# A change to a kernel

A Trainium2 kernel in Tile. Each change is traced through the code before it is run; then its result is given, and at the end why.

## The inputs

From the reference program:

~~~python
kernel_name = 'mk_conv_attn_hybrid_d2_conv_nchw256_8f0463'
~~~

The reference program's inputs, by name, type and shape:

~~~text
x: float32 [8, 256, 32, 32]
L0_conv_q_w: float32 [256, 256]
L0_conv_kv_w: float32 [512, 256]
L0_conv_proj_w: float32 [256, 256]
L0_conv_proj_b: float32 [256]
L0_conv_norm_w: float32 [256]
L0_conv_norm_b: float32 [256]
L0_conv_global_tokens: float32 [256]
L0_conv_ln1_w: float32 [1]
L0_conv_ln1_b: float32 [1]
L0_conv_gqk_w: float32 [512, 256]
L0_conv_gqk_b: float32 [512]
L0_conv_dconv_w: float32 [4, 256, 1, 3, 3]
L0_conv_dconv_b: float32 [4, 256]
L1_attn_Wq: float32 [256, 256]
L1_attn_bq: float32 [256]
L1_attn_Wk: float32 [256, 256]
L1_attn_bk: float32 [256]
L1_attn_Wv: float32 [256, 256]
L1_attn_bv: float32 [256]
L1_ffn_Wr: float32 [256, 8]
L1_ffn_br: float32 [8]
L1_ffn_W1: float32 [8, 256, 256]
L1_ffn_b1: float32 [8, 256]
L1_ffn_g1: float32 [8, 256]
L1_ffn_be1: float32 [8, 256]
L1_ffn_m1: float32 [8, 256]
L1_ffn_v1: float32 [8, 256]
L1_ffn_W2: float32 [8, 256, 256]
L1_ffn_b2: float32 [8, 256]
L1_ffn_g2: float32 [8, 256]
L1_ffn_be2: float32 [8, 256]
L1_ffn_m2: float32 [8, 256]
L1_ffn_v2: float32 [8, 256]
L1_ffn_Wo: float32 [8, 256, 256]
L1_ffn_bo: float32 [8, 256]
~~~

## The kernel

This version passes the check below. Parts that the changes do not touch are left out, as marked.

~~~python
from contextlib import ExitStack
from functools import partial
import concourse.bass as bass
import concourse.tile as tile
from concourse import mybir
from concourse._compat import with_exitstack
F32 = mybir.dt.float32
I32 = mybir.dt.int32
AF = mybir.ActivationFunctionType
ALU = mybir.AluOpType
AX = mybir.AxisListType
PSUM = bass.MemoryType.PSUM
DRAM = bass.MemoryType.DRAM
P = 128
C = 256
HW = 1024
HEADS = 8
DH = 32
SIDES = (32, 16, 11, 5)
OFFS = (0, 1024, 1280, 1401)
NK = 1426
NKC = 12
NE = 8
SCALE0 = DH ** -0.5
SCALE1 = C ** -0.5
PACE = 2.8
# ... lines 27 to 32 stand in the diff
K_ID, K_GRP, K_HEAD, K_ONE, K_I32, K_SEL, K_S11, K_S5, K_END = 0, 128, 256, 384, 512, 544, 560, 681, 706
V_NW, V_NB, V_PB, V_GLO, V_GB, V_LW, V_LB, V_DW, V_DB, V_END = 0, 2, 4, 6, 8, 12, 13, 14, 86, 94
class Kit:
# ... lines 36 to 38 left out
    def tile(self, pool, shape, tag, bufs=None):
# ... lines 40 to 45 left out
    def layernorm(self, src, dst, n, eps, work, psum, affine=None):
        nc = self.nc
        for s0 in range(0, n, 512):
            w = min(512, n - s0)
            a, d = src[:, :, s0 : s0 + w], dst[:, :, s0 : s0 + w]
            mean = self.tile(psum, [P, 512], "sm")
# ... lines 52 to 61 left out
            var = self.tile(psum, [P, 512], "sm")
            for i, (t, tw) in enumerate(tiles):
# ... lines 64 to 86 left out
            rb = self.tile(psum, [P, 512], "sm")
# ... lines 88 to 105 left out
def chain(*gens):
    for g in gens:
        yield from g
def layer0_general(tc, kit, nb, x, t1, consts, consts8, vecs, q_t, kv_t, proj_t, gqk_t):
    nc = tc.nc
    T = kit.tile
    with ExitStack() as ctx:
        wp = ctx.enter_context(tc.tile_pool(name="w0", bufs=1))
        work = ctx.enter_context(tc.tile_pool(name="work0", bufs=1))
        psum = ctx.enter_context(tc.tile_pool(name="psum0", bufs=2, space=PSUM))
# ... lines 116 to 139 left out
        def db(c, s):
            return vec[:, V_DB + c * 4 + s : V_DB + c * 4 + s + 1]
        mid = T(wp, [P, 8], "mid")
# ... lines 143 to 200 left out
        def prepare_keys(b):
# ... lines 202 to 266 left out
            acc = ks[b] = T(work, [P, 2, NK], "acc", bufs=3)
# ... lines 268 to 270 left out
        def prepare_values(b):
            acc = vs[b] = T(work, [P, 2, NK], "acc", bufs=3)
# ... lines 273 to 275 left out
        def transpose_values(b):
            acc = vs.pop(b)
            for i in range(0, NKC, 2):
# ... lines 279 to 286 left out
                for group in whole:
                    w, g = group[0][1], len(group)
                    src = ps[:w, u * C : (u + g) * C].rearrange("p (a j d) -> p a j d", j=2, d=DH)
                    dst = vext[:w, i + u : i + u + g].rearrange("p u a s d -> p (u a) s d")
# ... lines 291 to 293 left out
        def global_token(b):
# ... lines 295 to 316 left out
            pt = T(work, [P, NKC * 8], "gpt")
# ... lines 318 to 364 left out
            wv = T(work, [P, 4], "wv")
# ... lines 366 to 393 left out
            bd = T(work, [P, 2, P], "bd")
# ... lines 395 to 407 left out
            bdt = T(work, [P, 2, P], "bdt")
# ... lines 409 to 426 left out
        def project_queries(n):
# ... lines 428 to 430 left out
            for half in range(2):
                sl = slice(half * 512, half * 512 + 512)
# ... lines 433 to 441 left out
        def row_maxima(n):
            qa, ka = qaug[n], kaug[n % 3]
            mx = T(work, [P, 2, 8, 2], "mx")
            for qt in range(8):
# ... lines 446 to 448 left out
                for s in range(2):
                    sl = slice(s * 512, s * 512 + 512)
# ... lines 451 to 467 left out
        def attend(n, background, steps):
            pair = n % 4
            qa, ka = qaug.pop(n), kaug[n % 3]
            av = T(work, [P, HW], "av")
            for half in range(2):
                sl = slice(half * 512, half * 512 + 512)
                pv = T(psum, [P, 512], "pv")
                late = None
                def values(kc, w, pt):
                    for j in range(2):
                        nc.tensor.matmul(
                            pv[64 * j : 64 * j + 64, :],
                            lhsT=vext[:w, kc, pair, j : j + 2, :].rearrange("p s d -> p (s d)"),
                            rhs=pt[:w, j, :],
                            start=kc == 0,
                            stop=kc == NKC - 1,
                        )
                for kc, (k0, w) in enumerate(KEY_CHUNKS):
# ... lines 486 to 491 left out
                    pt = T(work, [P, 2, 512], "pt", bufs=3)
# ... lines 493 to 495 left out
                    late = kc, w, pt
# ... lines 497 to 500 left out
        def finish(n, av):
            b, pair = divmod(n, 4)
            if pair == 0:
                atts[b] = T(work, [P, 2, HW], "att")
            if pair % 2 == 0:
                atts[b, "q"] = T(work, [P, 8, 4, DH], "attq")
            aq = atts[b, "q"]
            ps = T(psum, [P, 8, 4, DH], "sc")
            for qt in range(8):
                nc.tensor.transpose(
                    ps[:, qt].rearrange("p s d -> p (s d)"), av[:, qt * P : (qt + 1) * P], ident
                )
            r = T(work, [P, 8, 2], "attr")
            nc.vector.reciprocal(r, ps[:, :, 1:3, 0])
            a0 = 2 * (pair % 2)
            nc.vector.tensor_tensor(
                aq[:, :, a0 : a0 + 2, :], ps[:, :, 0::3, :], r.unsqueeze(3).to_broadcast([P, 8, 2, DH]), ALU.mult
            )
            if pair % 2:
                ps = T(psum, [P, HW], "sc")
                for qt in range(8):
                    nc.tensor.transpose(
                        ps[:, qt * P : (qt + 1) * P], aq[:, qt].rearrange("p s d -> p (s d)"), ident
                    )
                nc.scalar.copy(atts[b][:, pair // 2, :], ps)
            if pair < 3:
                return
            att, mt, xt = atts[b], mts.pop(b), xs.pop(b)
            for m in range(2):
                ps = T(psum, [P, HW], "sc")
                for half in range(2):
                    sl = slice(half * 512, half * 512 + 512)
                    for c in range(2):
                        nc.tensor.matmul(
                            ps[:, sl],
                            lhsT=mt[:, c, m * P : (m + 1) * P],
                            rhs=att[:, c, sl],
                            start=c == 0,
                            stop=c == 1,
                        )
                nc.vector.scalar_tensor_tensor(
                    xt[:, m, :], ps, vec[:, V_PB + m : V_PB + m + 1], xt[:, m, :], ALU.add, ALU.add
                )
            nc.gpsimd.dma_start(t1[b], xt)
            if b + 2 < nb:
                xs[b + 2] = load_x(b + 2)
        steps = 3
# ... lines 548 to 553 left out
        done = None
        background = None
        for n in range(4 * nb):
# ... lines 557 to 565 left out
            if done is not None:
                finish(*done)
            if pair == 0:
                ahead = (prepare_keys(b + 1),) if b + 1 < nb else ()
                background = chain(global_token(b), *ahead)
            elif pair == 2:
                background = prepare_values(b + 1) if b + 1 < nb else chain()
            done = n, attend(n, background, steps)
            if pair % 2:
                advance(background, 10**6)
        finish(*done)
class Flow:
# ... lines 578 to 587 left out
    def __init__(self, tc, kit):
        nc = tc.nc
        self.tc, self.kit = tc, kit
        self.now = dict.fromkeys(("PE", "DVE", "ACT", "POOL", "SP"), 0.0)
        self.last = {}
        self.ready, self.read, self.writer, self.rings = {}, {}, {}, {}
        self.pe = self.Engine(self, "PE", nc.tensor)
        self.ve = self.Engine(self, "DVE", nc.vector)
        self.act = self.Engine(self, "ACT", nc.scalar)
# ... lines 597 to 603 stand in the diff
        self.ready[t.name] = self.end(ring[-bufs]) if len(ring) >= bufs else 0.0
        ring.append(t.name)
        return t
    def end(self, name):
        return max(self.ready.get(name, 0.0), self.read.get(name, 0.0))
    def free(self, tag, bufs=1):
        ring = self.rings.get(tag, [])
        return self.end(ring[-bufs]) if len(ring) >= bufs else 0.0
    def cost(self, engine, op, out, ins):
# ... lines 613 to 621 left out
        if engine == "PE":
# ... lines 623 to 626 left out
        psum = any(i.space == PSUM for i in ins)
        if engine == "ACT":
            return 0.2 + 0.00087 * n
        if engine == "POOL":
            if n <= 64 and op == "tensor_tensor":
                return 0.3 + 0.17 * n if n <= NKC else 0.3
# ... lines 633 to 638 left out
    def note(self, engine, op, ins, args, kwargs):
        aps = [a for a in (*args, *kwargs.values()) if hasattr(a, "tensor") or hasattr(a, "space")]
        out = kwargs.get("out", args[0] if args else aps[0])
        srcs = [a for a in aps if a is not out]
        prev = self.last.get(engine)
        if prev is not None:
# ... lines 645 to 650 left out
        self.last[engine] = ins.ins.name
        start = self.now[engine]
        names = [self.key(a) for a in srcs]
        o = self.key(out)
        for n in (*names, o):
# ... lines 656 to 661 stand in the diff
        self.writer[o] = engine
        for n in names:
            self.read[n] = max(self.read.get(n, 0.0), end + lag)
# ... lines 665 to 667 left out
    def spawn(self, gen, rank):
        thread = [gen, next(gen, None), rank]
        if thread[1] is not None:
            at = next((i for i, t in enumerate(self.threads) if t[2] > rank), len(self.threads))
            self.threads.insert(at, thread)
        return thread
    def runnable(self, need):
        engine, tiles, tag = need
        if engine is None:
            return tiles()
        at = max([self.ready.get(self.key(t), 0.0) for t in tiles], default=0.0)
        pe = self.now["PE"]
        if tag is not None:
            at = max(at, self.free(tag, BUFS[tag]))
        if engine == "PE":
            return not self.closed and self.credit > 0 and at + MARGIN <= pe
        return max(at, self.now[engine]) <= pe + AHEAD[engine]
    def resume(self, thread):
        pe = self.now["PE"]
        thread[1] = next(thread[0], None)
        if thread[1] is None:
            self.threads = [t for t in self.threads if t is not thread]
        self.credit -= self.now["PE"] - pe
    def step(self, pace=None):
        self.closed = pace is None
# ... lines 693 to 699 left out
    def finish(self, rank):
        while any(t[2] <= rank for t in self.threads):
            self.credit, self.closed = 1.0, False
            ready = [t for t in self.threads if self.runnable(t[1])]
            self.resume((ready or [t for t in self.threads if t[1][0] is not None])[0])
def attention(tc, kit, nb, x, t1, t2, hn, bounds, vecs, q_t, kv_t, proj_t, gqk_t, wqk, wqkv, vecs1, w1_d, w1c, gate_d, wrc):
    nc = tc.nc
    f = Flow(tc, kit)
    with ExitStack() as ctx:
        wp = ctx.enter_context(tc.tile_pool(name="w0", bufs=1))
        work = ctx.enter_context(tc.tile_pool(name="work0", bufs=1))
        psum = ctx.enter_context(tc.tile_pool(name="psum0", bufs=1, space=PSUM))
        def T(pool, shape, tag, bufs=1):
            return f.tile(pool, shape, tag, bufs=bufs)
        def small():
            return T(psum, [P, 512], "sm", bufs=2)
        def load_x(b):
            xp = T(work, [P, 2, NK], "xp")
            f.sp.dma_start(xp[:, :, 0:HW], x[b].rearrange("(k p) n -> p k n", p=P))
            return xp
        xs = {0: load_x(0)}
        def weight(src, tag, width, pool=wp):
            w = T(pool, [P, 2, width], tag)
            nc.scalar.dma_start(w, src.rearrange("(k p) f -> p k f", p=P))
# ... lines 724 to 739 left out
        def db(c, s):
            return vec[:, V_DB + c * 4 + s : V_DB + c * 4 + s + 1]
        mid = T(wp, [P, 8], "mid")
        f.ve.tensor_scalar(
            mid, vec[:, V_DW : V_DW + 72].rearrange("p (a t) -> p a t", t=9)[:, :, 4], 1.0, None, ALU.add
        )
# ... lines 746 to 751 stand in the diff
        def mix():
            y = T(wp, [P, 2], "gy")
            f.ve.tensor_copy(y, vec[:, V_LB : V_LB + 1].to_broadcast([P, 2]))
            fx = T(wp, [P, 2], "gf")
            f.act.activation(fx, y, AF.Gelu)
            yield pe(fx, tag="sm")
# ... lines 758 to 768 left out
            wv = T(wp, [P, 4], "gwv")
            f.ve.tensor_tensor(wv, ps[:, 0:4], vec[:, V_GB : V_GB + 4], ALU.add)
            f.ve.tensor_scalar(wv[:, 0:2], wv[:, 0:2], SCALE0, None, ALU.mult)
            wk = T(wp, [P, 2, DH], "wk")
            f.ve.tensor_tensor(
                wk,
                con[:, None, K_I32 : K_I32 + DH].to_broadcast([P, 2, DH]),
                wv[:, 2:4].unsqueeze(2).to_broadcast([P, 2, DH]),
                ALU.mult,
            )
            yield pe(wk, tag="sm")
# ... lines 780 to 783 left out
            f.ve.tensor_tensor(
                wa,
                ps[:, :64].rearrange("p (c w) -> p c w", c=2),
                wv[:, 0:2].unsqueeze(2).to_broadcast([P, 2, DH]),
# ... lines 788 to 791 left out
            f.ve.tensor_tensor(wa, wa, r.unsqueeze(2).to_broadcast([P, 2, DH]), ALU.subtract)
            yield act(wa)
            f.act.activation(wa, wa, AF.Exp)
            yield ve(wa)
            rs = T(wp, [P, 2], "wars")
# ... lines 797 to 803 stand in the diff
                    head.rearrange("p (h w) -> p h w", h=4),
                    wa[:, c : c + 1, :].to_broadcast([P, 4, DH]),
                    ALU.mult,
                )
            yield pe(bd, tag="sm")
            ps = small()
# ... lines 810 to 816 stand in the diff
            for c in range(2):
                f.pe.matmul(
                    ps[:, c * C : (c + 1) * C], lhsT=bdt[:, c, :], rhs=pjw[:, c, :], start=True, stop=True
                )
            yield ve(ps)
            raw = T(work, [P, 2, C], "s")
            f.ve.tensor_copy(raw, ps.rearrange("p (c q) -> p c q", c=2))
            for c in range(2):
                f.ve.tensor_scalar(mt[:, c, :], raw[:, c, :], vec[:, V_NW + c : V_NW + c + 1], None, ALU.mult)
            yield pe(raw, tag="sm")
            ps = small()
            for m in range(2):
                for c in range(2):
                    f.pe.matmul(
                        ps[:, m : m + 1],
                        lhsT=raw[:, c, m * P : (m + 1) * P],
# ... lines 833 to 837 left out
            f.ve.tensor_tensor(bias, ps[:, 0:2], vec[:, V_PB : V_PB + 2], ALU.add)
        ks, qs, vts = {}, {}, {}
        def pe(*tiles, tag=None):
            return "PE", tiles, tag
        def ve(*tiles):
            return "DVE", tiles, None
        def act(*tiles, tag=None):
            return "ACT", tiles, tag
        def pool(*tiles):
            return "POOL", tiles, None
        def until(cond):
            return None, cond, None
# ... lines 850 to 857 stand in the diff
                    for k in range(2):
                        f.pe.matmul(
                            ps[:, :w],
                            lhsT=kvw[:, k, m * P : (m + 1) * P],
                            rhs=xp[:, k, s0 : s0 + w],
                            start=k == 0,
# ... lines 864 to 882 stand in the diff
                yield until(lambda: len(todo) > m)
                c, p, acc = todo[m]
                for s, n in enumerate(SIDES):
                    o = OFFS[s]
                    pin = p[:, o : o + n * n].rearrange("p (h w) -> p h w", h=n)
                    pout = acc[:, o : o + n * n].rearrange("p (h w) -> p h w", h=n)
                    for tap in range(9):
                        dy, dx = tap // 3 - 1, tap % 3 - 1
                        if tap == 4:
                            continue
                        y0, y1, x0, x1 = max(0, -dy), n - max(0, dy), max(0, -dx), n - max(0, dx)
                        o_ap = pout[:, y0:y1, x0:x1]
                        yield ve(p, acc)
                        f.ve.scalar_tensor_tensor(
                            o_ap, pin[:, y0 + dy : y1 + dy, x0 + dx : x1 + dx], dw(c, s, tap), o_ap, ALU.mult, ALU.add
                        )
                done.append(acc)
        def statistics(st, n, eps, mean=None):
            var = T(work, [P, n], f"var{n}")
            dev = T(work, [P, n], f"dev{n}")
            if mean is not None:
# ... lines 904 to 911 left out
        def by_tokens(accs, dst, k0):
# ... lines 913 to 943 left out
        def prepare(b, todo, done, freed):
# ... lines 945 to 1009 left out
            for c in range(2):
                yield until(lambda: c == 0 or turn[0] >= 2 * b - 1)
                q = qs[b, c] = T(work, [P, HW], "q", bufs=3)
                for half in range(2):
                    sl = slice(half * 512, half * 512 + 512)
                    yield pe(xp, tag="sm")
                    ps = small()
                    for k in range(2):
                        f.pe.matmul(
                            ps,
                            lhsT=qw[:, k, c].rearrange("p j d -> p (j d)"),
                            rhs=xp[:, k, sl],
# ... lines 1022 to 1024 left out
                    f.act.activation(q[:, sl], ps, AF.Copy, scale=vec[:, V_NW + c : V_NW + c + 1])
        def keys_and_values(b, done, freed):
            yield until(lambda: len(done) == 2)
            vts[b] = []
            for k0 in range(0, NKC, 4):
                vt = T(work, [P, 4, C], "vt", bufs=6)
                yield from by_tokens(done[:2], vt, k0)
                vts[b].append(vt)
            freed.append(True)
            yield until(lambda: len(done) == 4)
            for k0 in range(0, NKC, 4):
                kt = T(work, [P, 4, C], "kt")
                yield from by_tokens(done[2:], kt, k0)
                s0, w = KEY_SLICES[k0 // 4]
                for c in range(2):
                    if k0 == 0:
                        yield until(lambda: c == 0 or turn[0] >= 2 * b - 1)
                        ks[b, c] = T(work, [P, NK], "kn", bufs=3)
                    yield pe(kt, tag="sm")
                    ps = small()
                    for u, (_, tw) in enumerate(KEY_CHUNKS[k0 : k0 + 4]):
                        f.pe.transpose(ps[:, u * P : u * P + tw], kt[:tw, u, c * P : (c + 1) * P], ident[:tw, :tw])
# ... lines 1047 to 1090 stand in the diff
                    sl = slice(half * 512, half * 512 + 512)
                    yield pe(atts[b, 0], atts[b, 1], tag="sm")
                    ps = small()
                    for c in range(2):
                        f.pe.matmul(
                            ps, lhsT=mt[:, c, m * P : (m + 1) * P], rhs=atts[b, c][:, sl], start=c == 0, stop=c == 1
                        )
                    yield ve(ps, t)
# ... lines 1099 to 1104 stand in the diff
            for g in range(0, tiles, 2):
                yield pe(src, tag="sm")
                ps = small()
                for u in range(2):
                    for c in range(2):
                        o = u * C + c * P
                        f.pe.transpose(ps[:, o : o + P], src[:, c, (g + u) * P : (g + u + 1) * P], ident)
# ... lines 1112 to 1116 left out
            for g in range(0, tiles, 4):
# ... lines 1118 to 1120 left out
                f.pool.tensor_tensor(
                    diag,
                    ident[:, None, :].to_broadcast([P, m, P]),
                    r[:, g : g + m].unsqueeze(2).to_broadcast([P, m, P]),
                    ALU.mult,
                )
                yield pe(diag, tag="sm")
                rb = small()
                f.pe.matmul(
                    rb[:, : m * P], lhsT=kit.ones, rhs=diag.rearrange("p t q -> p (t q)"), start=True, stop=True
                )
# ... lines 1132 to 1141 stand in the diff
                v = T(work, [P, 8, C], "v")
                for g in range(4):
                    yield pe(t, tag="sm")
                    ps = small()
                    for u in range(2):
                        tok = slice((2 * g + u) * P, (2 * g + u + 1) * P)
                        for k in range(2):
                            f.pe.matmul(
                                ps[:, u * C : (u + 1) * C], lhsT=t[:, k, tok], rhs=wv[:, k, :], start=k == 0, stop=k == 1
                            )
                    f.act.activation(v[:, 2 * g : 2 * g + 2, :], ps.rearrange("p (u c) -> p u c", u=2), AF.Copy)
                for n in range(4):
                    q = slice(n * C, n * C + C)
                    if n % 2 == 0:
                        y = T(work, [P, 2, 512], "y")
                        for m in range(2):
                            yield pe(t, tag="sm")
                            ps = small()
                            for k in range(2):
                                f.pe.matmul(
                                    ps,
                                    lhsT=gw[:, k, m * P : (m + 1) * P],
                                    rhs=t[:, k, n * C : n * C + 512],
                                    start=k == 0,
# ... lines 1166 to 1174 stand in the diff
                            kc = 2 * g + u
                            for k in range(2):
                                f.pe.matmul(
                                    ps[:, u * C : (u + 1) * C],
                                    lhsT=t[:, k, kc * P : (kc + 1) * P],
                                    rhs=y[:, k, n % 2 * C : n % 2 * C + C],
# ... lines 1181 to 1189 stand in the diff
            for i in range(4 * nb):
                yield until(lambda: len(probabilities) > i)
# ... lines 1192 to 1222 stand in the diff
                    o, ps.rearrange("p (m q) -> p m q", m=2), rec[:, None, :].to_broadcast([P, 2, C]), ALU.mult
                )
                for m in range(2):
                    f.ve.scalar_tensor_tensor(o[:, m, :], o[:, m, :], gb[:, m : m + 1], res[:, m, :], ALU.add, ALU.add)
                f.sp.dma_start(t2[b][:, :, q], o)
# ... lines 1228 to 1234 stand in the diff
                for k in range(2):
                    f.pe.matmul(
                        ps[:, m * width : (m + 1) * width],
                        lhsT=cm[:, k, m * P : (m + 1) * P],
                        rhs=src[:, k, :],
                        start=k == 0,
                        stop=k == 1,
                    )
# ... lines 1243 to 1252 stand in the diff
                for m in range(2):
                    f.ve.tensor_scalar(
                        cm[:, k, m * P : (m + 1) * P], ident, float(k == m), 1.0 / C, ALU.mult, ALU.subtract
                    )
            yield pe(raw, tag="sm")
            ps = small()
            for m in range(2):
                for k in range(2):
                    f.pe.matmul(
                        ps[:, m * C : (m + 1) * C],
                        lhsT=raw[:, k, m * P : (m + 1) * P],
                        rhs=raw[:, k, C:],
                        start=k == 0,
# ... lines 1266 to 1274 stand in the diff
            f.ve.tensor_scalar(gm, gm, 1.0 / C, None, ALU.mult)
            for k in range(2):
                f.ve.tensor_scalar(gw[:, k, :], gw[:, k, :], gm[:, k : k + 1], None, ALU.subtract)
            yield pe(bqkv, tag="sm")
            ps = small()
            for m in range(2):
                for k in range(2):
                    f.pe.matmul(
                        ps[:, m : m + 1],
                        lhsT=raw[:, k, C + m * P : C + (m + 1) * P],
                        rhs=bqkv[:, k : k + 1],
                        start=k == 0,
                        stop=k == 1,
                    )
# ... lines 1289 to 1348 stand in the diff
    with ExitStack() as ctx:
        wp = ctx.enter_context(tc.tile_pool(name="w1", bufs=1))
        work = ctx.enter_context(tc.tile_pool(name="work1", bufs=1))
        psum = ctx.enter_context(tc.tile_pool(name="psum1", bufs=2, space=PSUM))
        def load(b):
            t = T(work, [P, 2, HW], "t", bufs=2)
# ... lines 1355 to 1359 left out
        bias = T(wp, [P, 6], "bqkv")
        nc.scalar.dma_start(bias, vecs1)
        hs = {}
        def before(b):
            h = hs[b] = T(work, [P, 2, HW], "h")
            yield from kit.layernorm(ts[b], h, HW, 1e-5, work, psum)
        def after(b):
            h = T(work, [P, 2, HW], "hn")
            yield from kit.layernorm(ts[b], h, HW, 1e-5, work, psum)
            nc.gpsimd.dma_start(hn[b], h)
            nc.gpsimd.dma_start(t2[b], ts.pop(b))
            if b + 2 < nb:
# ... lines 1372 to 1374 left out
        if nb > 1:
            ts[1] = load(1)
        for b in range(nb):
            h, t = hs.pop(b), ts[b]
# ... lines 1379 to 1381 left out
            for i, dst in enumerate((q, k)):
                for m in range(2):
                    ps = T(psum, [P, HW], "sc")
                    o = i * C + m * P
                    for half in range(2):
                        sl = slice(half * 512, half * 512 + 512)
# ... lines 1388 to 1407 left out
            def probabilities(qt):
                ps = T(psum, [P, HW], "sc")
                for half in range(2):
                    sl = slice(half * 512, half * 512 + 512)
# ... lines 1412 to 1449 left out
            late = None
            for qt in range(8):
                ahead = probabilities(qt + 1) if qt < 7 else None
                if qt % 2 == 0:
                    pt = T(work, [P, 8, C], "pt", bufs=2)
                transposed(qt, p, pt)
                if late is not None:
                    output(*late)
                    late = None
                if qt % 2:
                    late = qt // 2, pt
# ... lines 1461 to 1465 left out
def experts(tc, kit, nb, t2, hn, w1c, w2_d, wo_d, vecs2, bo_d, gate_d, wrc, consts8, out):
    nc = tc.nc
    T = kit.tile
    with ExitStack() as ctx:
        wp = ctx.enter_context(tc.tile_pool(name="w2", bufs=1))
        work = ctx.enter_context(tc.tile_pool(name="work2", bufs=2))
        psum = ctx.enter_context(tc.tile_pool(name="psum2", bufs=2, space=PSUM))
# ... lines 1473 to 1482 left out
        raw = T(wp, [P, 10, 2 * NE], "raw")
# ... lines 1484 to 1498 left out
        wr = T(wp, [P, 2 * NE], "wr")
# ... lines 1500 to 1528 left out
        def first(i):
            tile_i, e, b, sl = where(i)
# ... lines 1531 to 1536 left out
        def second(i):
            _, e, _, sl = where(i)
            h = h2s[i] = T(work, [P, 2, 512], "h2", bufs=10)
            layer(h, w2, e, h1s.pop(i), 2, 3)
        def gated(i):
            _, e, _, sl = where(i)
            h = h2s[i]
            nc.vector.tensor_tensor(h, h, gb[:, e : e + 1, sl].to_broadcast([P, 2, 512]), ALU.mult)
        def third(i):
            tile_i, e, b, sl = where(i)
# ... lines 1547 to 1569 left out
        total = 2 * nb * NE
# ... lines 1571 to 1581 left out
        ps = T(psum, [P, 8, NE], "sc")
# ... lines 1583 to 1601 left out
        ps = T(psum, [P, HW], "sc")
# ... lines 1603 to 1607 left out
        for e in range(NE):
            ps = T(psum, [P, HW], "sc")
            for half in range(2):
                sl = slice(half * 512, half * 512 + 512)
# ... lines 1612 to 1646 left out
):
    nc = tc.nc
    nb = x.shape[0]
    kit = Kit(nc)
    T = kit.tile
    cpool = ctx.enter_context(tc.tile_pool(name="const", bufs=1))
    dram = ctx.enter_context(tc.tile_pool(name="dram", bufs=1, space=DRAM))
    con = kit.con = T(cpool, [P, K_END], "con")
    nc.scalar.dma_start(con, consts)
    kit.ident = con[:, K_ID : K_ID + P]
    kit.ones = con[:, K_ONE : K_ONE + P]
    kit.inv = T(cpool, [P, P], "inv")
    nc.vector.memset(kit.inv, 1.0 / C)
    kit.mhalf = T(cpool, [P, 1], "mhalf")
    nc.vector.memset(kit.mhalf, -0.5)
# ... lines 1662 to 1668 stand in the diff
    flag = T(cpool, [P, 1], "flag")
    check(tc, kit, bounds, flag)
    last = partial(experts, tc, kit, nb, t2, hn, w1c, w2_d, wo_d, vecs2, bo_d, gate_d, wrc, consts8, out)
    last()
    bad = nc.values_load(flag[0:1, 0:1].bitcast(I32), min_val=0, max_val=0x7FFFFFFF)
    with tc.If(bad > 0):
        layer0_general(tc, kit, nb, x, t1, consts, consts8, vecs0, q_t, kv_t, proj_t, gqk_t)
        layer1_general(tc, kit, nb, t1, t2, hn, wqkv, vecs1)
        last()
def check(tc, kit, bounds, flag):
    nc = tc.nc
    T = kit.tile
    with tc.tile_pool(name="chk", bufs=1) as work, tc.tile_pool(name="pchk", bufs=1, space=PSUM) as psum:
        tot = T(work, [P, 2], "tot")
        for i, t in enumerate(bounds):
            nc.vector.tensor_reduce(tot[:, i : i + 1], t, AX.X, ALU.add)
        nc.vector.tensor_scalar(tot, tot, LIMIT, None, ALU.is_le)
        ps = T(psum, [P, 2], "chk")
        nc.tensor.matmul(ps, lhsT=kit.ones, rhs=tot, start=True, stop=True)
# ... lines 1688 to 1710 left out
def _layout(i):
# ... lines 1712 to 1715 left out
    def wide(v):
# ... lines 1717 to 1731 left out
    wr = np.asarray(i["L1_ffn_Wr"]).reshape(2, P, NE).transpose(1, 0, 2).reshape(P, 2 * NE)
# ... lines 1733 to 1753 left out
def kernel(**inputs):
# ... lines 1755 to 1758 left out
    for name, a in _layout(inputs).items():
        arrays[f"in_{name}_dram"] = a
        args.append(nc.dram_tensor(f"in_{name}_dram", a.shape, mybir.dt.from_np(a.dtype), kind="ExternalInput").ap())
    nb = arrays["in_x_dram"].shape[0]
    args.append(nc.dram_tensor("out_0_dram", (nb, C, HW), F32, kind="ExternalOutput").ap())
# ... lines 1764 to 1767 left out
~~~

## The check

Each version is built for the chip and then run in the instruction-level simulator with its race detector on. The run must end, and the outputs must be finite and agree with the reference within bounds. A version can fail by a data race, a semaphore race, a deadlock, NaN or inf, wrong values, a read of memory that it has not written, or a refusal by the build. The simulator fills memory that was never written with NaN and refuses most reads of bytes that still belong to an earlier tile. Tile gives a tile its slot at its first write; tiles of one tag take their slots in the order in which the code first writes them, while other ready work may be reordered; a deadlock over slots is found when the kernel is built.

## Change 1, to the kernel above

~~~diff
--- before.py
+++ after.py
@@ -27,6 +27,8 @@
 MARGIN = 1.5
 AHEAD = {"DVE": 6.0, "ACT": 1.0, "POOL": 4.0, "SP": 10.0}
 BUFS = {"sm": 2}
+GROUP = 4
+NBOUND = 64
 LIMIT = 1e12
 KEY_CHUNKS = [(i * P, min(P, NK - i * P)) for i in range(NKC)]
 KEY_SLICES = [(0, 512), (512, 512), (1024, 402)]
@@ -597,7 +599,7 @@
         self.pool = self.Engine(self, "POOL", nc.gpsimd)
         self.sp = self.Engine(self, "SP", nc.sync)
         self.threads = []
-        self.credit = 0.0
+        self.credit, self.port = 0.0, 0.0
     def tile(self, pool, shape, tag, bufs=1):
         t = self.kit.tile(pool, shape, tag, bufs=bufs)
         ring = self.rings.setdefault(tag, [])
@@ -656,6 +658,10 @@
             if self.writer.get(n) != engine:
                 start = max(start, self.ready.get(n, 0.0))
         cost = self.cost(engine, op, out, srcs)
+        wide = [a for a in srcs if a.space != PSUM and a.free_size() > 4]
+        if engine == "POOL" or engine == "DVE" and wide and (len(wide) > 1 or op in ("tensor_scalar", "tensor_copy")):
+            start = max(start, self.port)
+            self.port = start + cost
         self.now[engine] = end = start + cost
         lag = 3.0 if "dma" in op else 0.15
         self.ready[o] = max(self.ready.get(o, 0.0), end + lag)
@@ -746,6 +752,7 @@
         hi, lo = bounds
         for t in bounds:
             f.pool.memset(t, 0.0)
+        column = iter(range(NBOUND))
         def rstd(out, var, eps, scale=1.0):
             f.ve.tensor_scalar(out, var, scale, eps, ALU.mult, ALU.add)
             f.pool.tensor_tensor(out, out, kit.mhalf[: out.shape[0], 0:1].to_broadcast(out.shape), ALU.pow)
@@ -797,7 +804,7 @@
             f.ve.tensor_reduce(rs, wa, AX.X, ALU.add)
             f.ve.reciprocal(rs, rs)
             f.ve.tensor_tensor(wa, wa, rs.unsqueeze(2).to_broadcast([P, 2, DH]), ALU.mult)
-            bd = T(wp, [P, 2, P], "bd")
+            bd = T(work, [P, 2, P], "rec1")
             for c in range(2):
                 f.ve.tensor_tensor(
                     bd[:, c, :].rearrange("p (h w) -> p h w", h=4),
@@ -810,7 +817,7 @@
             for c in range(2):
                 f.pe.transpose(ps[:, c * P : (c + 1) * P], bd[:, c, :], ident)
             yield ve(ps)
-            bdt = T(wp, [P, 2, P], "bdt")
+            bdt = T(work, [P, 2, P], "junk")
             f.ve.tensor_copy(bdt, ps[:, :C].rearrange("p (c q) -> p c q", c=2))
             yield pe(bdt, tag="sm")
             ps = small()
@@ -850,8 +857,9 @@
         def maps(xp, todo, done, freed):
             for m in (2, 3, 0, 1):
                 c = m % 2
-                yield until(lambda: len(done) >= len(todo) - 1)
+                yield until(lambda: len(done) >= len(todo) - 1 and len(todo) < 2 + 2 * len(freed))
                 p = T(work, [P, NK], "p", bufs=2)
+                acc = T(work, [P, NK], "acc", bufs=2)
                 for s0, w in KEY_SLICES:
                     yield pe(xp, tag="sm")
                     ps = small()
@@ -864,19 +872,16 @@
                             stop=k == 1,
                         )
                     f.act.activation(p[:, s0 : s0 + w], ps[:, :w], AF.Copy)
-                yield until(lambda: len(todo) < 2 + 2 * len(freed))
-                yield pool(p)
-                acc = T(work, [P, NK], "acc", bufs=2)
-                for s, n in enumerate(SIDES):
-                    o = OFFS[s]
-                    f.pool.tensor_scalar(
-                        acc[:, o : o + n * n],
-                        p[:, o : o + n * n],
-                        mid[:, c * 4 + s : c * 4 + s + 1],
-                        db(c, s),
-                        ALU.mult,
-                        ALU.add,
-                    )
+                    for s, n in enumerate(SIDES):
+                        a, z = max(OFFS[s], s0), min(OFFS[s] + n * n, s0 + w)
+                        if a < z:
+                            f.act.activation(
+                                acc[:, a:z],
+                                ps[:, a - s0 : z - s0],
+                                AF.Identity,
+                                bias=db(c, s),
+                                scale=mid[:, c * 4 + s : c * 4 + s + 1],
+                            )
                 todo.append((c, p, acc))
         def convolve(todo, done):
             for m in range(4):
@@ -1047,44 +1052,55 @@
                     f.act.activation(ks[b, c][:, s0 : s0 + w], ps[:, :w], AF.Copy)
         def ahead(b):
             todo, done, freed = [], [], []
-            f.spawn(keys_and_values(b, done, freed), 1)
-            f.spawn(convolve(todo, done), 2)
-            f.spawn(prepare(b, todo, done, freed), 3)
+            f.spawn(keys_and_values(b, done, freed), 2)
+            f.spawn(convolve(todo, done), 3)
+            f.spawn(prepare(b, todo, done, freed), 4)
         def scores(b, c, sl, kc):
             k0, w = KEY_CHUNKS[kc]
             t = T(psum, [P, 4, 512], "sc")
             for j in range(4):
                 r = slice(DH * j, DH * j + DH)
                 f.pe.matmul(t[:w, j, :], lhsT=ks[b, c][r, k0 : k0 + w], rhs=qs[b, c][r, sl], start=True, stop=True)
-            pt = T(work, [P, 4, 512], "pt", bufs=2)
+            pt = T(work, [P, 4, 512], "pt", bufs=3)
             f.act.activation(pt[:w], t[:w], AF.Exp, scale=SCALE0)
             return pt
         def values(b, c, kc, pt, pv):
             w = KEY_CHUNKS[kc][1]
-            for what in range(2):
-                for j in range(4):
-                    h = 4 * c + j
-                    lhsT = kit.ones[:w, :DH] if what else vts[b][kc // 4][:w, kc % 4, h * DH : (h + 1) * DH]
-                    f.pe.matmul(
-                        pv[DH * j : DH * j + DH, what, :],
-                        lhsT=lhsT,
-                        rhs=pt[:w, j, :],
-                        start=kc == 0,
-                        stop=kc == NKC - 1,
-                    )
-        def normalise(b, c, sl, av):
+            for j in range(4):
+                h = 4 * c + j
+                f.pe.matmul(
+                    pv[DH * j : DH * j + DH, :],
+                    lhsT=vts[b][kc // 4][:w, kc % 4, h * DH : (h + 1) * DH],
+                    rhs=pt[:w, j, :],
+                    start=kc == 0,
+                    stop=kc == NKC - 1,
+                )
+        def add(kc, pts, s):
+            w = KEY_CHUNKS[kc][1]
+            if kc % GROUP == 1:
+                f.ve.tensor_tensor(s, pts[kc - 1], pts[kc], ALU.add)
+            elif kc % GROUP:
+                f.ve.tensor_tensor(s[:w], s[:w], pts[kc][:w], ALU.add)
+        def sums(kc, s, total):
+            for j in range(4):
+                f.pe.matmul(
+                    total[DH * j : DH * j + DH, :],
+                    lhsT=kit.ones[:, :DH],
+                    rhs=s[:, j, :],
+                    start=kc == GROUP - 1,
+                    stop=kc == NKC - 1,
+                )
+        def normalise(b, c, sl, av, n):
             yield ve(av)
             rec = T(work, [P, 512], "rec")
             f.ve.reciprocal(rec, av[:, 1, :])
             yield pool(rec)
             f.pool.tensor_tensor(atts[b, c][:, sl], av[:, 0, :], rec, ALU.mult)
-            for o in (0, C):
-                f.pool.tensor_tensor(hi, hi, av[:, 1, o : o + C], ALU.add)
-            for o in (0, C):
-                f.pool.tensor_tensor(lo, lo, rec[:, o : o + C], ALU.add)
+            yield act(rec)
+            f.act.activation(av[:, 1, :], rec, AF.Copy, accum_out=lo[:, n : n + 1])
         def project(b):
-            yield until(lambda: scored[0] >= b - 1)
-            t = T(work, [P, 2, HW], "t", bufs=2)
+            yield until(lambda: scored[0] >= b)
+            t = T(work, [P, 2, HW], "t")
             f.sp.dma_start(t, x[b].rearrange("(k p) n -> p k n", p=P))
             for m in range(2):
                 for half in range(2):
@@ -1099,6 +1115,7 @@
                     f.ve.scalar_tensor_tensor(t[:, m, sl], ps, bias[:, m : m + 1], t[:, m, sl], ALU.add, ALU.add)
             f.sp.dma_start(t1[b], t)
             tokens.append(t)
+            projected[0] += 1
         def scale_tokens(src, n):
             tiles = n // P
             st = T(work, [P, tiles, 6], f"st{tiles}")
@@ -1132,10 +1149,10 @@
                 yield ve(rb)
                 d = src[:, :, g * P : (g + m) * P]
                 f.ve.tensor_tensor(d, d, rb[:, None, : m * P].to_broadcast([P, 2, m * P]), ALU.mult)
-        turn, scored, written, tokens, probabilities = [0], [0], [0], [], []
+        turn, projected, scored, taken, written, tokens, probabilities = [0], [0], [0], [0], [0], [], []
         def layer1():
             for b in range(nb):
-                yield until(lambda: len(tokens) > b)
+                yield until(lambda: len(tokens) > b and ready)
                 t = tokens[b]
                 yield from scale_tokens(t, HW)
                 yield until(lambda: written[0] >= 4 * b)
@@ -1166,9 +1183,9 @@
                                     stop=k == 1,
                                 )
                             f.act.activation(y[:, m, :], ps, AF.Identity, bias=gu[:, m : m + 1])
-                    yield until(lambda: 4 * b + n < written[0] + 2)
-                    p1 = T(work, [P, 8, C], "p1", bufs=2)
+                    p1 = []
                     for g in range(4):
+                        yield until(lambda: 16 * b + 4 * n + g < 4 * taken[0] + 6)
                         yield pe(y, tag="sm")
                         ps = small()
                         for u in range(2):
@@ -1181,9 +1198,8 @@
                                     start=k == 0,
                                     stop=k == 1,
                                 )
-                        f.act.activation(
-                            p1[:, 2 * g : 2 * g + 2, :], ps.rearrange("p (u c) -> p u c", u=2), AF.Exp, scale=SCALE1
-                        )
+                        p1.append(T(work, [P, 2, C], "p1", bufs=6))
+                        f.act.activation(p1[g], ps.rearrange("p (u c) -> p u c", u=2), AF.Exp, scale=SCALE1)
                     probabilities.append((b, q, p1, v))
                 scored[0] += 1
         def outputs():
@@ -1192,31 +1208,34 @@
                 b, q, p1, v = probabilities[i]
                 res = T(work, [P, 2, C], "res", bufs=2)
                 f.sp.dma_start(res, t1[b][:, :, q])
-                yield pool(p1)
+                yield pool(*p1)
                 s = T(work, [P, 2, C], "s")
-                f.pool.tensor_tensor(s, p1[:, 0:2, :], p1[:, 2:4, :], ALU.add)
-                f.pool.tensor_tensor(s, s, p1[:, 4:6, :], ALU.add)
-                f.pool.tensor_tensor(s, s, p1[:, 6:8, :], ALU.add)
+                f.pool.tensor_tensor(s, p1[0], p1[1], ALU.add)
+                f.pool.tensor_tensor(s, s, p1[2], ALU.add)
+                f.pool.tensor_tensor(s, s, p1[3], ALU.add)
                 f.pool.tensor_tensor(s[:, 0, :], s[:, 0, :], s[:, 1, :], ALU.add)
-                f.pool.tensor_tensor(hi, hi, s[:, 0, :], ALU.add)
                 yield pe(s, tag="sm")
                 ps = small()
                 f.pe.matmul(ps[:, :C], lhsT=kit.ones, rhs=s[:, 0, :], start=True, stop=True)
                 yield ve(ps)
                 rec = T(work, [P, C], "rec1")
+                junk = T(work, [P, C], "junk")
+                n = next(column)
+                f.act.activation(junk, ps[:, :C], AF.Copy, accum_out=hi[:, n : n + 1])
                 f.ve.reciprocal(rec, ps[:, :C])
-                f.pool.tensor_tensor(lo, lo, rec, ALU.add)
-                yield pe(p1, v, tag="sm")
+                f.act.activation(junk, rec, AF.Copy, accum_out=lo[:, n : n + 1])
+                yield pe(*p1, v, tag="sm")
                 ps = small()
                 for m in range(2):
                     for kc in range(8):
                         f.pe.matmul(
                             ps[:, m * C : (m + 1) * C],
                             lhsT=v[:, kc, m * P : (m + 1) * P],
-                            rhs=p1[:, kc, :],
+                            rhs=p1[kc // 2][:, kc % 2, :],
                             start=kc == 0,
                             stop=kc == 7,
                         )
+                taken[0] += 1
                 yield ve(ps, rec)
                 o = T(work, [P, 2, C], "o", bufs=2)
                 f.ve.tensor_tensor(
@@ -1228,7 +1247,7 @@
                 yield from scale_tokens(o, C)
                 f.sp.dma_start(hn[b][:, :, q], o)
                 written[0] += 1
-        def centred(src, width, dst):
+        def centred(cm, src, width, dst):
             yield pe(src, cm, tag="sm")
             ps = small()
             for m in range(2):
@@ -1243,10 +1262,11 @@
             yield act(ps)
             f.act.activation(dst, ps[:, : 2 * width].rearrange("p (m f) -> p m f", m=2), AF.Copy)
         def weights1():
-            raw = T(work, [P, 2, 512], "p1", bufs=2)
+            raw = T(work, [P, 2, 512], "y")
             f.sp.dma_start(raw, wqk)
-            wvr = T(work, [P, 2, C], "p1", bufs=2)
+            wvr = T(work, [P, 2, C], "p1", bufs=6)
             f.sp.dma_start(wvr, wqkv.rearrange("(k p) f -> p k f", p=P)[:, :, 2 * C :])
+            cm = T(work, [P, 2, C], "p1", bufs=6)
             bqkv = T(wp, [P, 6], "bqkv")
             f.sp.dma_start(bqkv, vecs1)
             for k in range(2):
@@ -1266,9 +1286,9 @@
                         stop=k == 1,
                     )
             yield ve(ps)
-            g = T(work, [P, 2, C], "t", bufs=2)
+            g = T(work, [P, 2, C], "p1", bufs=6)
             f.ve.tensor_copy(g, ps.rearrange("p (m f) -> p m f", m=2))
-            yield from centred(g, C, gw)
+            yield from centred(cm, g, C, gw)
             yield ve(gw)
             gm = T(wp, [P, 2], "gm")
             f.ve.tensor_reduce(gm, gw, AX.X, ALU.add)
@@ -1289,60 +1309,82 @@
             yield ve(ps)
             u0 = T(wp, [P, 2, 1], "u0")
             f.ve.tensor_copy(u0, ps[:, 0:2].unsqueeze(2))
-            yield from centred(u0, 1, gu.unsqueeze(2))
-            yield from centred(wvr, C, wv)
+            yield from centred(cm, u0, 1, gu.unsqueeze(2))
+            yield from centred(cm, wvr, C, wv)
             f.ve.tensor_copy(gb, bqkv[:, 4:6])
             for e in range(NE):
                 we = T(work, [P, 2, C], "res", bufs=2)
                 f.sp.dma_start(we, w1_d[:, e])
                 yield act(we)
                 wc = T(work, [P, 2, C], "o", bufs=2)
-                yield from centred(we, C, wc)
+                yield from centred(cm, we, C, wc)
                 f.sp.dma_start(w1c[:, e], wc)
             wr = T(wp, [P, 2, NE], "wr")
             f.sp.dma_start(wr, gate_d[:, : 2 * NE].rearrange("p (k e) -> p k e", k=2))
             wrs = T(wp, [P, 2, NE], "wrs")
-            yield from centred(wr, NE, wrs)
+            yield from centred(cm, wr, NE, wrs)
             f.sp.dma_start(wrc, wrs)
-        cm, gw, wv = (T(wp, [P, 2, C], tag) for tag in ("cm", "gw", "wv"))
+            ready.append(True)
+        gw, wv = (T(wp, [P, 2, C], tag) for tag in ("gw", "wv"))
+        ready = []
         gu, gb = (T(wp, [P, 2], tag) for tag in ("gu", "gb"))
         mt = T(wp, [P, 2, C], "mt")
         bias = T(wp, [P, 2], "mtb")
+        def after_unit(b, c, sl, av, n):
+            yield until(lambda: projected[0] >= b)
+            yield from normalise(b, c, sl, av, n)
+            if c and sl.start:
+                f.spawn(project(b), 1)
         atts = {}
         ahead(0)
-        f.spawn(mix(), 3)
-        f.finish(3)
-        f.spawn(chain(weights1(), outputs()), 4)
-        f.spawn(layer1(), 5)
+        f.spawn(mix(), 4)
+        f.finish(4)
+        f.spawn(chain(weights1(), outputs()), 5)
+        f.spawn(layer1(), 6)
         steps = [(b, c, half, kc) for b in range(nb) for c in range(2) for half in range(2) for kc in range(NKC)]
-        late = None
-        for i in range(len(steps) + 1):
+        pts, due = {}, None
+        for i in range(len(steps) + 2):
             if i < len(steps):
                 b, c, half, kc = steps[i]
                 sl = slice(half * 512, half * 512 + 512)
                 if (c, half, kc) == (0, 0, 0):
-                    f.finish(3)
+                    f.finish(4)
                     if b + 1 < nb:
                         ahead(b + 1)
                 if (half, kc) == (0, 0):
                     turn[0] = 2 * b + c
                     atts[b, c] = T(work, [P, HW], "att", bufs=2)
-                pt = scores(b, c, sl, kc)
+                pts[i] = scores(b, c, sl, kc)
                 f.step()
-            if late is not None:
-                b1, c1, sl1, kc1, pt1 = late
+            if due is not None:
+                kc2, s2, total2, av2, behind = due
+                sums(kc2, s2, total2)
+                if behind is not None:
+                    n = next(column)
+                    f.act.activation(av2[:, 1, :], total2, AF.Copy, accum_out=hi[:, n : n + 1])
+                    f.spawn(behind(n), 0)
+                due = None
+            if 1 <= i <= len(steps):
+                b1, c1, half1, kc1 = steps[i - 1]
                 if kc1 == 0:
-                    pv = T(psum, [P, 2, 512], "pv")
-                values(b1, c1, kc1, pt1, pv)
+                    pv = T(psum, [P, 512], "pv")
+                    total = T(psum, [P, 512], "total")
+                if kc1 % GROUP == 1:
+                    s = T(work, [P, 4, 512], "psum")
+                values(b1, c1, kc1, pts[i - 1], pv)
+                add(kc1, {kc1 - 1: pts.get(i - 2), kc1: pts[i - 1]}, s if kc1 else None)
+                pts.pop(i - 2, None)
+                behind = None
                 if kc1 == NKC - 1:
-                    av = T(work, [P, 2, 512], "av", bufs=1)
-                    f.act.activation(av, pv, AF.Copy)
-                    behind = normalise(b1, c1, sl1, av)
-                    f.spawn(chain(behind, project(b1)) if sl1.start and c1 else behind, 0)
+                    f.finish(0)
+                    av = T(work, [P, 2, 512], "av")
+                    f.act.activation(av[:, 0, :], pv, AF.Copy)
+                    behind = partial(after_unit, b1, c1, slice(half1 * 512, half1 * 512 + 512), av)
+                if kc1 % GROUP == GROUP - 1:
+                    due = kc1, s, total, av if behind else None, behind
             if i < len(steps):
-                late = b, c, sl, kc, pt
                 f.step(PACE)
-        f.finish(5)
+        f.finish(6)
 def layer1_general(tc, kit, nb, t1, t2, hn, wqkv, vecs1):
     nc = tc.nc
     T = kit.tile
@@ -1662,7 +1704,8 @@
     t1, t2, hn = ([T(dram, [P, 2, HW], f"{name}_{b}") for b in range(nb)] for name in ("t1", "t2", "hn"))
     w1c = T(dram, [P, NE, 2, C], "w1c")
     wrc = T(dram, [P, 2, NE], "wrc")
-    bounds = [T(cpool, [P, C], f"bound{i}") for i in range(2)]
+    assert 8 * nb <= NBOUND
+    bounds = [T(cpool, [P, NBOUND], f"bound{i}") for i in range(2)]
     attention(
         tc, kit, nb, x, t1, t2, hn, bounds, vecs0, q_t, kv_t, proj_t, gqk_t, wqk, wqkv, vecs1, w1_d, w1c, gate_d, wrc
     )
~~~

### Trace

1. Hunks in order.
- `GROUP = 4`, `NBOUND = 64`.
- `self.port` and the `wide` test: cost model only, which moves the emission order of threads.
- `column`: index into `hi`, `lo`.
- `bd` moves to tag "rec1", `bdt` to "junk", pool `work`, one slot each.
- `maps`: `acc` is written by ACT from PSUM `ps`; the Pool block, its `until` and `yield pool(p)` go.
- Ranks shift by one; "pt" bufs 2 to 3.
- `values` loses the ones matmul; `add` sums `pt` on DVE into `s` (SBUF tag "psum", [P,4,512]); `sums` writes PSUM "total".
- `normalise`: Pool adds replaced by ACT Copy with `accum_out=lo`.
- `project`: "t" to one slot, `scored[0] >= b`, `projected`.
- `layer1` waits on `ready`; "p1" becomes [P,2,C], six slots, gated by `taken`.
- `outputs`: `junk`, `accum_out` into `hi`, `lo`.
- `weights1`: `raw` to "y"; `cm`, `g` to "p1", where `wvr` already was.
- Main loop: `due`, `after_unit`, `f.finish(0)`, two extra trips.
- `bounds` shrink to [P,64].

2. PSUM banks: "sm" 2, "sc" 4, "pv" [P,512] 1, "total" 1, which is 8 of 8. Before, "pv" held 2.

3. SBUF per partition, in bytes. Added: "pt" +8192, "psum" +8192, "junk" +1024. Removed: "t" 8192; "p1" from 2×8192 to 6×2048, 4096; `cm` 2048; `bd`, `bdt` 2048; bounds 2×(1024−256) = 1536. Added 17408, removed 17920, net −512. "y" was already 4096 and "rec1" 1024.

4. `acc` ranges. Slice (0,512): s=0, 0:512. Slice (512,512): s=0, 512:1024; s=1 gives a=1024, z=1024, skipped. Slice (1024,402): 1024:1280, 1280:1401, 1401:1426. All 1426 columns are written before `todo.append`. ACT may read PSUM, and bias and scale are [P,1] SBUF pointers; the value is `ps*mid + db`, as before. Can "acc" (two slots) be asked for early? For m index 2, `len(todo) < 2 + 2*len(freed)` holds the thread until `freed.append(True)`, after `by_tokens(done[:2], ...)` is emitted.

5. Main loop by hand, first unit (kc1 = i−1).
- i=1, kc1=0: `pv`, `total` named; `add` does nothing.
- i=2, kc1=1: `s = pts[0] + pts[1]`; `pts.pop(0)` follows the add. `pts[2]` was written earlier in this trip, so three tiles are live in three slots.
- i=3: `pts[3]` needs the slot of `pts[0]`, whose readers were emitted at i=1 and i=2.
- i=4, kc1=3: `due` set. i=5: `sums(3)` with `start=True`; kc1=4 makes no `s`.
- i=6, kc1=5: new `s` in the single slot, after `sums(3)` was emitted.
- i=9: `sums(7)`. i=12, kc1=11: w = 1426−1408 = 18, so `s[:18]` adds `pts[11][:18]`; rows 18 to 127 keep chunks 8 to 10. Full-height adds occur at kc 1, 5, 9 only, all of width 128, so unwritten `pt` rows are never read.
- i=13: `sums(11)` stops the group through `total2`, before `total` is rebound. The next `total` is first written at i=17.
- i=len+1: the last `due` is served.

6. Written-bits of "total". Output j covers partitions 32j to 32j+31. The Trainium skill, PSUM — Partial Sum Buffer, says groups in different quadrants of one bank are independent and column tiles may share a bank. Each j starts at kc=3 and adds at 7 and 11; all four use rows 0 to 127, one row tile. The sum covers all 1426 keys.

7. `av` (one slot). ACT writes `av[:,0,:]` at kc1=11 and `av[:,1,:]` one trip later; `behind(n)` is spawned after both. Is the next `av` written before the readers are emitted? `f.finish(0)` precedes it and drains the rank-0 thread. The later write `av[:,1,:] = rec` follows the reciprocal that reads it, a dependency on one tile that Tile tracks, and nothing reads it afterwards.

8. Can `f.finish(0)` stall? `resume` picks `ready`, else the first thread with an engine, so an `until` is never forced. The chain: `after_unit(b)` needs `projected >= b`; `project(b-1)` was spawned by the previous unit, itself drained, and needs `scored >= b-1`; `layer1` batch b−2 needs `tokens`, `ready`, `written >= 4(b-2)` and `taken`; `outputs` needs `probabilities`. Gate numbers: i=0 uses indices 0 to 3 < 6; i=1 index 6 needs taken ≥ 1, which needs only `probabilities[0]`; i=5 index 23 needs taken ≥ 5. Each link rests on earlier work, so some thread is always eligible.

9. "p1" ring. `weights1` holds `wvr`, `cm`, `g` (three of six); `layer1` allocates only after `ready`. Tile k reuses tile k−6, of unit (k−6)//4, and the gate gives that unit < `taken`, raised after its Pool adds and matmuls are emitted. The lines writing `cm` use the local name, and `centred` now receives it at every call.

10. "t", one slot: `project(b)` loads after `scored >= b`, when all reads of `t(b-1)` by `layer1` are emitted; `outputs` reads `t1[b]` from DRAM. The load sits on the SP queue and waits for PE matmuls of `layer1`, which may wait for "p1" slots freed by `outputs` work emitted earlier, whose `res` loads precede this load. No cycle forms. "att" (two slots): `atts[b,0]` is first written in `normalise`, after `projected >= b`. "y": `raw`'s readers all precede `ready`. "rec1" and "junk": `mix` is drained by `f.finish(4)` before `outputs` starts.

11. Bounds. Columns taken: 4 per batch by the main loop, 4 by `outputs`, 8·nb in all, each once; `assert 8 * nb <= NBOUND` covers it. Both tiles are memset to 0 first, so `check` reads written bytes. Each `accum_out` is a row sum over 512 or 256 finite values.

12. Legality of `AF.Copy` with `accum_out`. The Trainium skill, ScalarE activation tables, says the accumulator output works the same whichever table is read, and also that Copy gets its own operand handling in the compiler back end; it names no limit on the accumulator for it. Operands are fp32, PSUM or SBUF input, SBUF output. The builder's own check is not in the printed lines, so this remains a risk and not a finding.

13. Neighbours in `outputs`: the new ACT read `activation(junk, ps[:, :C], ...)` stands beside the DVE `reciprocal(rec, ps[:, :C])`, two readers of one bank, which the skill's PSUM page counts as a collision if they overlap. Both address the same tile, and Tile serialises same-bank pairs of two engines within a tensor.

14. Weighing. No certain fault was found in slots, banks, indices or values. Possible faults, in order: a refusal of Copy with an accumulator output, then a slot deadlock through an allocation in omitted lines under the new emission order. The riskiest new access is the write into a reused "p1" slot, closed by `16 * b + 4 * n + g < 4 * taken[0] + 6`. The forecast is a pass.

Verdict before the run: it passes the check (chance of passing: 73 in 100).

### Result

The version passed the check.

## Why change 1 passed

A near version deadlocked:

~~~text
DeadlockException: Deadlock detected!
Tile att_702_3434 (needed by I-3802, InstTensorTensor from kernel.py::586) is waiting for a slot of tag 'att' of pool 'work0' (bufs=2); all of that tag's slots are held by att_415_1998, att_534_2626.
If the tiles on a line above must be live at the same time, raise bufs= for their tag or give some of them another tag.
  line 1804, in kernel: with tile.TileContext(nc) as tc:
~~~

From that version to this one (the hunks that bear on the fault; 4 others are left out):

~~~diff
--- before.py
+++ after.py
@@ -1116,4 +1116,5 @@
             f.sp.dma_start(t1[b], t)
             tokens.append(t)
+            projected[0] += 1
         def scale_tokens(src, n):
             tiles = n // P
@@ -1149,5 +1150,5 @@
                 d = src[:, :, g * P : (g + m) * P]
                 f.ve.tensor_tensor(d, d, rb[:, None, : m * P].to_broadcast([P, 2, m * P]), ALU.mult)
-        turn, scored, taken, written, tokens, probabilities = [0], [0], [0], [0], [], []
+        turn, projected, scored, taken, written, tokens, probabilities = [0], [0], [0], [0], [0], [], []
         def layer1():
             for b in range(nb):
@@ -1331,13 +1332,14 @@
         bias = T(wp, [P, 2], "mtb")
         def after_unit(b, c, sl, av, n):
+            yield until(lambda: projected[0] >= b)
             yield from normalise(b, c, sl, av, n)
             if c and sl.start:
-                yield from project(b)
+                f.spawn(project(b), 1)
         atts = {}
         ahead(0)
-        f.spawn(mix(), 3)
-        f.finish(3)
-        f.spawn(chain(weights1(), outputs()), 4)
-        f.spawn(layer1(), 5)
+        f.spawn(mix(), 4)
+        f.finish(4)
+        f.spawn(chain(weights1(), outputs()), 5)
+        f.spawn(layer1(), 6)
         steps = [(b, c, half, kc) for b in range(nb) for c in range(2) for half in range(2) for kc in range(NKC)]
         pts, due = {}, None
~~~

The tightest place is tag "att", `T(work, [P, HW], "att", bufs=2)`. Each batch takes both slots, `atts[b, 0]` and `atts[b, 1]`, and they come free only after the matmuls in `project(b)` read them. The first write of the next batch's tile is `f.pool.tensor_tensor(atts[b, c][:, sl], ...)` in `normalise`. The check's rule is that a tile gets its slot at its first write, and `note` holds each engine to program order, so that write must not be emitted ahead of the work that releases the slot where that work depends on what comes behind the write on its engine.

`yield until(lambda: projected[0] >= b)` in `after_unit` keeps this right. `projected[0] += 1` ends `project`, so every reader of batch b−1's pair is emitted before batch b's first write.

The near version has no `projected` counter. Its `after_unit` went straight into `normalise`, while `project`, in an earlier thread, could still be held at its `scored` gate; that version's own gate line, and whether it had `f.finish(0)`, are not printed. Its message matches: `att_702_3434`, needed by the tensor-tensor I-3802, waits while `att_415_1998` and `att_534_2626` hold both slots. These are likely the previous batch's pair. The rest of the cycle likely runs through the Pool adds of `outputs` emitted behind that write; the message does not name it.

The kernel before the change has the same "att" line. There `project` had no single-slot "t" and waited only for `scored[0] >= b - 1`, which likely let it run in time; no line forced that.

The trace in hindsight. Step 10 decided it: "att" is first written in `normalise` after `projected >= b`, the gate the near version lacks. Step 8 showed the `until` chain cannot stall. No step's conclusion is found false, but two have wrong wording. In step 8 the choice of thread is made in `finish`, which passes it to `resume`. In step 5 the adds at kc 2, 3, 6, 7 and 10 also cover 128 rows, through `[:w]`; only the unsliced adds are at kc 1, 5 and 9. Step 10 rests partly on left-out lines of `scale_tokens`. The pass settles both doubts of step 14 for the build and the simulator: Copy with `accum_out` was accepted, and no slot deadlock arose from the omitted lines. Copy with an accumulator output on the chip: not run.

To carry over. When a change delays the thread that last reads a tag's tiles (here `project`, behind a stricter `scored` gate), find the first write of the next tile of that tag. Where each engine is held to program order, as here, check that it is emitted after those readers, by an explicit gate or otherwise.
